# A change to a kernel

A Trainium2 kernel in raw Bass. Each change is traced through the code before it is run; then its result is given, and at the end why.

## The inputs

From the reference program:

~~~python
kernel_name = 'mk_adj_preln_d4_adj_64_9318b7'
~~~

The reference program's inputs, by name, type and shape:

~~~text
x: float32 [4096, 64]
adj: float32 [4096, 4096]
L0_gnn_t: float32 [1]
L1_gnn_W: float32 [2, 128, 64]
L2_gnn_weight: float32 [64, 64]
L2_gnn_bias: float32 [64]
L3_gnn_t: float32 [1]
L3_gnn_B: float32 [64, 64]
L3_gnn_W1: float32 [65, 256]
L3_gnn_b1: float32 [256]
L3_gnn_W2: float32 [256, 64]
L3_gnn_b2: float32 [64]
~~~

## The kernel

This version passes the check below. Parts that the changes do not touch are left out, as marked.

~~~python
from contextlib import ExitStack
import numpy as np
import concourse.bass as bass
from concourse import mybir
ALU = mybir.AluOpType
ACT = mybir.ActivationFunctionType
AX_X = mybir.AxisListType.X
F32 = mybir.dt.float32
F16 = mybir.dt.float16
BF16 = mybir.dt.bfloat16
U16 = mybir.dt.uint16
P = 128
N = 4096
D = 64
NT = N // P
W = 512
NC = N // W
TQ = 2
NQ = NT // TQ
BLK = TQ * W
CH = 4 * D
EPS = 1e-5
PRO_GROUPS = 4
SCRATCH = 1024
L0, L1A, L1B, L2, L3 = range(5)
SWEEPS = (L0, L1A, L1B, L3)
PAIRS = NQ // 2
PAIR = 2 * BLK
def cached_pairs(c):
    return (0, 4)
CACHE_SLOT = {}
for _c in range(NC):
    for _k in cached_pairs(_c):
        for _q in (2 * _k, 2 * _k + 1):
            CACHE_SLOT[_c, _q] = len(CACHE_SLOT)
NSLOTS = len(CACHE_SLOT)
MOST_CACHED = max(len(cached_pairs(_c)) for _c in range(NC))
def cached_before(c, i):
    return sum(len(cached_pairs(k)) > i for k in range(c))
def ch(p, c):
    return NC - 1 - c if p in (L1A, L2) else c
FIRST = {L0: (1, 0, 2, 3, 5, 4, 6, 7), L1A: (2, 3, 5, 0, 4, 6, 1, 7), L2: (1, 2, 3, 5, 0, 4, 6, 7)}
def pair_order(p, c):
    if c == 0 and p in FIRST:
        return FIRST[p]
    return tuple(range(PAIRS)) if p in (L0, L1A, L2) else tuple(range(PAIRS - 1, -1, -1))
def block_at(p, c, b):
    return 2 * pair_order(p, c)[b // 2] + b % 2
LAND = 5
IN_SLOT = {}
LOADS = {(_p, _c): [] for _p in range(5) for _c in range(NC)}
def assign_slots():
    held = [None] * LAND
    uses = [[] for _ in range(LAND)]
    last = [-1] * LAND
    came = [0] * LAND
    for p in range(5):
        for c in range(NC):
            order = pair_order(p, c)
            here = [(p * NC + c) * PAIRS + i for i in range(PAIRS)]
            for slot in range(LAND):
                if held[slot] and held[slot][0] == ch(p, c):
                    i = order.index(held[slot][1])
                    last[slot] = here[i]
                    uses[slot].append((p, c, i))
                    IN_SLOT[p, c, i] = (slot, came[slot])
            for i, k in enumerate(order):
                if (ch(p, c), 2 * k) in CACHE_SLOT or (p, c, i) in IN_SLOT:
                    continue
                slot = last.index(min(last))
                came[slot] += 1
                LOADS[p, c].append((k, slot, tuple(uses[slot])))
                held[slot], uses[slot], last[slot] = (ch(p, c), k), [(p, c, i)], here[i]
                IN_SLOT[p, c, i] = (slot, came[slot])
assign_slots()
SCALE = 4096.0
NEIGH = 100
BIT = 128.0
L2_UNSCALE = 2.0 ** (127 - NEIGH) / SCALE
COLS = {}
_at = 0
for _name, _n in (("hop0", P), ("hop1", P), ("l2w", P), ("bT", P), ("w1t", 2),
                  ("b1", 2), ("t", 1), ("bias", D), ("ident", P), ("join", D), ("full", 1),
                  ("w1", 256), ("w2", 2 * D), ("b2", D)):
    COLS[_name] = (_at, _at + _n)
    _at += _n
NCOLS = _at
LATE_FROM = COLS["w1"][0]
def sweep_no(p, c, i=NQ - 1):
    return NQ * (NC * SWEEPS.index(p) + c) + i
def nat_no(p, c, i=0):
    return {L0: c, L1A: 8 + c, L1B: 16 + 2 * c + i, L2: 32 + 2 * c + i, L3: 48 + c}[p]
def copied_no(p, c, i=0):
    return {L0: c, L1B: 8 + 2 * c + i, L2: 24 + c, L3: 32 + c}[p]
def tr_no(p, c):
    return {L0: c, L1A: 8 + c, L1B: 16 + c, L2: 24 + c}[p]
TOTALS = {L1A: (1, 2, 3, 4, 7, 9, 10, 11, 12, 15), L1B: (0, 5, 6, 8, 13, 14)}
def totals_at(p, c):
    return [b for b in range(NQ) if block_at(p, c, b) in TOTALS.get(p, ())]
def totalled_no(p, c, b):
    first, second = (TQ * len(TOTALS[k]) for k in (L1A, L1B))
    at = TQ * totals_at(p, c).index(b) + TQ
    return (first - 1) * c + at - 1 if p == L1A else (first - 1) * NC + second * c + at
def hop_no(p, c):
    return {L0: c, L1A: 8 + c}[p]
def tanh_no(p, c):
    return {L1A: c, L1B: 8 + c}[p]
def row_no(p, c):
    return {L0: c, L1B: 8 + c, L2: 16 + c, L3: 24 + c}[p]
def rows_in_no(p, c):
    return row_no(p, c) - NC
def norm_no(p, c):
    return PRO_GROUPS + row_no(p, c)
MASKS = 8
LEAD = 6
LAG = 3
COUNTS_FIRST = {8 + _i: (2 * _i, 2 * _i + 1) for _i in range(7)}
COUNTS_FIRST[NQ - 1] = (NQ - 2,)
WRING = 4
def evac_on_dve(c):
    return (10, 14) if c == 0 else (3, 13)
def tri_pair(n):
    return n % 2 if n < NQ else (n - NQ) % 3
def tri_before(n):
    earlier = [k for k in range(max(0, n - 3), n) if tri_pair(k) == tri_pair(n)]
    return earlier[-1] if earlier else None
LAST = P - 1
def mask_no(p, c, b):
    return (0 if p == L0 else NQ * NC) + NQ * c + b
def evac_no(c, b):
    on_dve = b in evac_on_dve(c)
    return sum((k in evac_on_dve(i)) == on_dve for i in range(c + 1) for k in range(b if i == c else NQ))
HT_PE = {L0: "turn", L1A: "turn", L1B: "turn", L2: 7}
HT_ACT = {L0: "turned", L1A: "turned", L1B: "turned", L2: 7}
ROWS_AT = 12
ROW_STAGES = {"rows": 4, "hidden": 2, "tanh0": 5, "tanh1": 6, "intra": 9}
ROW_STAGES_0 = {"rows": 11, "hidden": 9, "tanh0": 12, "tanh1": 13, "intra": 15}
STAGES_L0 = {0: 0, 1: 2, "part": 4, "stack": 6, 3: 7, 4: 9, "counts": 10, 5: 11, "weights": 12, 6: 13, 7: 15,
             "left": 16, "turn": 17, "turned": 17, "left out": 18, "hop": 19, "hopped": 20}
STAGES_L1A = {1: 2, "added": 4, "tanh": 6, "turn": 8, "turned": 9, "hop": 11, "hopped": 13}
STAGES_L2 = {0: 2, "join0": 4, "join1": 5, 4: 6, 5: 8, 6: 10, 7: 13, 8: 15}
STAGES_L1B = {1: 3, "added": 5, "tanh": 6, 3: 7, 4: 8, 5: 10, "turn": 12, "turned": 13, 6: 15, 7: 15}
QUICK = {L1A: {0: 0, 1: 1, 3: 1, 4: 1, 5: 1, 6: 2, 7: 5, "turn": 10, "turned": 10, "hop": 11, "hopped": 12, "part": 13,
               "stack": 14},
         L1B: {1: 1, "added": 2, "tanh": 3, "turn": 5, "turned": 5, "hop": 7, "hopped": 8},
         L2: {"tanh": 0, 4: 2, 5: 4, "turn": 8, "turned": 9, 6: 10, 7: 10, 8: 11,
              "row sums": 12},
         L3: {0: 0, 1: 1, 4: 3, 5: 5, 6: 6, 7: 8, 8: 10}}
def rows_by_sync(p, c):
    return p == L2 and c < NC - 1 or (p, c) == (L1B, NC - 1)
LEFT_L1A = {"counts": 3, "weights": 4, "left": 6, "left out": 8}
SUM_STAGES = {"sums": 3, "result": 7, "store": 11}
def stages_after(p, c, b, before, before2):
    def at_block(stages, e):
        return [(k, e) for k, at in stages.items() if at == b]
    if p != L0 and c == 0:
        found = at_block({k: at - NQ for k, at in STAGES_L0.items()}, before2) if p == L1A else []
        found += at_block(QUICK[p], before)
        if p == L3:
            found += at_block(ROW_STAGES_0, (p, c))
        return found + at_block({"rows": ROWS_AT}, (p, c)) if p == L1B else found
    if p == L3:
        return at_block(SUM_STAGES, before) + at_block(ROW_STAGES, (p, c))
    if p == L1B:
        found = at_block({8: 2}, before2) if before2 else []
        return found + at_block(STAGES_L1B, before) + at_block({"rows": ROWS_AT}, (p, c))
    stages = {L0: STAGES_L0, L1A: STAGES_L1A, L2: STAGES_L2}[p]
    found = at_block({k: at - NQ for k, at in stages.items()}, before2) if before2 else []
    found += at_block(stages, before) if before else []
    if p == L1A and c == 1:
        found += at_block(LEFT_L1A, (L0, NC - 1))
    return found
def early_stages(p, c, before, before2):
    if p == L2 and c == 0:
        return [(1, before), (8, before2)]
    return []
def last_stages(before):
    return [(k, before) for k in SUM_STAGES]
def sweep_steps(step, finish):
    for p in range(5):
        for c in range(NC):
            before = (p, c - 1) if c else ((p - 1, NC - 1) if p else None)
            before2 = (p, c - 2) if c > 1 else ((p - 1, NC - 2) if p and c == 0 else None)
            step(p, c, before, before2)
    finish((L3, NC - 1))
def gnn_kernel(nc, x_in, adj_in, left_in_d, wts_in, tri_in, out):
    x1_d = nc.dram_tensor("x1_rows", (P, NT * D), F32, kind="Internal").ap()
    x2_d = nc.dram_tensor("x2_rows", (P, NT * D), F32, kind="Internal").ap()
    x3_d = nc.dram_tensor("x3_rows", (P, NT * D), F32, kind="Internal").ap()
    left_d = nc.dram_tensor("left_weights", (NC, NT, W), U16, kind="Internal").ap()
    hT_d = nc.dram_tensor("rows_transposed", (NC, P, 2 * P), F32, kind="Internal").ap()
    counts_d = nc.dram_tensor("counts", (NC, NT, W), BF16, kind="Internal").ap()
    rows_from = {L1B: x1_d, L2: x2_d, L3: x3_d}
    rows_to = {L0: x1_d, L1B: x2_d, L2: x3_d, L3: out}
    with ExitStack() as ctx:
        def sb(name, shape, dt):
            return ctx.enter_context(nc.sbuf_tensor(name, shape, dt))
        def psum(name, shape, dt):
            return ctx.enter_context(nc.psum_tensor(name, shape, dt))
        def sem(name):
            return ctx.enter_context(nc.semaphore(name))
        cache = sb("cache", [P, NSLOTS * BLK], F32)
        land = sb("land", [P, LAND, PAIR], F32)
        X = [sb(f"X{i}", [P, NT * D], F32) for i in range(2)]
        uS = sb("uS", [P, MASKS * BLK], BF16)
        wS = sb("wS", [P, WRING * BLK], F16)
        wts = sb("wts", [P, LATE_FROM], F32)
        triA = sb("triA", [P, P], BF16)
        later = sb("later", [P, P], BF16)
        lowS = sb("lowS", [NT, 2 * W], U16)
        countS = sb("countS", [2 * NT, W], BF16)
        accS = sb("accS", [P, W], F32)
        rowsT = sb("rowsT", [P, 2 * P], F32)
        natS = sb("natS", [P, CH], F32)
        xin = sb("xin", [P, CH], F32)
        zS = sb("zS", [P, CH], F32)
        tS = sb("tS", [P, CH], F32)
        hS = sb("hS", [P, CH], F32)
        rowsum = sb("rowsum", [P, NT], F32)
        st = sb("st", [P, 16], F32)
        var = sb("var", [P, 8], F32)
        rstd = sb("rstd", [P, 8], F32)
        power = sb("power", [P, 8], F32)
        hbias = sb("hbias", [P, 2], F32)
        def totals(c):
            return uS[:, :].bitcast(F32)[:, c * W:(c + 1) * W]
        Z = wS[:, :].bitcast(F32)
        loS = later[0:NT, :].bitcast(F16)
        loadjS = lowS[:, :].bitcast(F32)
        partS = rowsT[:, :].bitcast(BF16)
        lomostS = partS[0:NT, :].bitcast(U16)
        loweightS = countS[NT:2 * NT, :].bitcast(U16)
        late_wts = wS[:, :].bitcast(F32)[:, 2 * W:2 * W + NCOLS - LATE_FROM]
        hidS = uS[:, :].bitcast(F32)[:, 0:2 * W]
        sideS = uS[:, :].bitcast(F32)[:, 2 * W:2 * W + 2 * CH]
        late_at = NSLOTS - 6
        pro = cache[:, late_at * BLK:(late_at + 2) * BLK]
        pro_sq = cache[:, (late_at + 2) * BLK:(late_at + 4) * BLK]
        tri_f = cache[:, (late_at + 4) * BLK:(late_at + 5) * BLK]
        x_all = X[1][:, :]
        pro_stats = tri_f[:, 2 * P:2 * P + 4 * NT]
        def pro_stat(k, g, n=1):
            return pro_stats[:, k * NT + g * 8:k * NT + (g + n) * 8]
        def pro_group(t, g, n=1):
            return t[:, g * 8 * D:(g + n) * 8 * D]
        accA = psum("accA", [P, 2, W], F32)
        work = psum("work", [P, 6, W], F32)
        spare, nat, tr = work[:, 0:4, :], work[:, 4, :], work[:, 5, :]
        sums_p = tr[:, CH:CH + NT]
        landed = [sem(f"landed{i}") for i in range(LAND)]
        cached_in = [sem(f"cached_in{i}") for i in range(MOST_CACHED)]
        wts_in_s, tri_in_s, late_wts_in = sem("wts_in"), sem("tri_in"), sem("late_wts_in")
        x_first_in, x_rest_in = sem("x_first_in"), sem("x_rest_in")
        swept = sem("swept")
        totalled, folded = sem("totalled"), sem("folded")
        sums_done, rowsum_ready = sem("sums_done"), sem("rowsum_ready")
        acc_evac = sem("acc_evac")
        nat_done, nat_evac, copy_used = sem("nat_done"), sem("nat_evac"), sem("copy_used")
        tr_done, tr_evac = sem("tr_done"), sem("tr_evac")
        h_ready = sem("h_ready")
        x_first, x_ready = sem("x_first"), sem("x_ready")
        hi_rows = sem("hi_rows")
        link = sem("link")
        const_ready = sem("const_ready")
        rows_in, rows_out = sem("rows_in"), sem("rows_out")
        rows_used, rows_ready = sem("rows_used"), sem("rows_ready")
        var_ready, rstd_ready = sem("var_ready"), sem("rstd_ready")
        mean_ready, centred = sem("mean_ready"), sem("centred")
        squared, scaled = sem("squared"), sem("scaled")
        power_ready, biased = sem("power_ready"), sem("biased")
        u_ready = sem("u_ready")
        counted, parts_out, stacked = sem("counted"), sem("parts_out"), sem("stacked")
        count_ready, counts_out = sem("count_ready"), sem("counts_out")
        hop_done, hop_evac, tanh_done = sem("hop_done"), sem("hop_evac"), sem("tanh_done")
        counts_in = [sem(f"counts_in{i}") for i in range(MASKS // 2)]
        left_adj, left_most, left_made, left_out = sem("left_adj"), sem("left_most"), sem("left_made"), sem("left_out")
        left_in = [sem(f"left_in{i}") for i in range(2)]
        hT_out = sem("hT_out")
        hT_in = [sem(f"hT_in{i}") for i in range(2)]
        left_rows = sem("left_rows")
        tri_done = sem("tri_done")
        w_ready, w_ready_dve, w_used, weighed = sem("w_ready"), sem("w_ready_dve"), sem("w_used"), sem("weighed")
        rows_centred, rows_squared, rows_scaled = sem("rows_centred"), sem("rows_squared"), sem("rows_scaled")
        side_step, side_ready = sem("side_step"), sem("side_ready")
        hidden_done, hidden_ready = sem("hidden_done"), sem("hidden_ready")
        intra_done = sem("intra_done")
        def wt(name, lo=0, hi=None, rows=(0, P)):
            a, b = COLS[name]
            of, at = (wts, 0) if a < LATE_FROM else (late_wts, LATE_FROM)
            return of[rows[0]:rows[1], a + lo - at:(b if hi is None else a + hi) - at]
        part_sums = wt("hop0")
        def tile(x, t):
            return x[:, t * D:(t + 1) * D]
        def chunk(x, c):
            return x[:, c * CH:(c + 1) * CH]
        def halves(c, lo):
            v = X[1][:, c * CH:(c + 1) * CH].bitcast(F16).rearrange("p (t w) -> p t w", w=2 * D)
            return v[:, :, lo:lo + D]
        def tile16(t):
            return X[1][:, t * D:(t + 1) * D].bitcast(F16)
        def block_of(p, c, b):
            what = (ch(p, c), block_at(p, c, b))
            if what in CACHE_SLOT:
                at = CACHE_SLOT[what]
                return cache[:, at * BLK:(at + 1) * BLK]
            at = (b % 2) * BLK
            return land[:, IN_SLOT[p, c, b // 2][0], at:at + BLK]
        def wait_landed(eng, p, c, b, first=False):
            k, q = ch(p, c), block_at(p, c, b)
            if (k, q) not in CACHE_SLOT:
                slot, came = IN_SLOT[p, c, b // 2]
                eng.wait_ge(landed[slot], 16 * came)
            elif p == L0 or first:
                i = cached_pairs(k).index(q // 2)
                eng.wait_ge(cached_in[i], 16 * (cached_before(k, i) + 1))
        def masks(b):
            return uS[:, (b % MASKS) * BLK:(b % MASKS + 1) * BLK]
        def weights(b):
            return wS[:, (b % WRING) * BLK:(b % WRING + 1) * BLK]
        def left_weights(c):
            return lowS[:, (c % 2) * W:(c % 2 + 1) * W]
        def rows_t(j):
            return rowsT[:, j * P:(j + 1) * P]
        def hidden_rows(c):
            return wS[:, (c % 2) * BLK:(c % 2 + 1) * BLK].bitcast(F32)[:, 0:2 * P]
        def nat_pair(j):
            return nat[:, 0:CH].rearrange("p (k j d) -> p j k d", k=2, j=2)[:, j]
        def hop_out(i):
            return spare[:, 2:4, 0:2 * P].rearrange("p b (t y d) -> p y b t d", y=2, d=D)[:, i]
        def nat_of(p, c):
            return accA[:, c % 2, :] if p == L2 else nat
        def tr_of(p, c):
            return (accA[:, c % 2, CH:2 * CH] if p == L2 else tr[:, 0:CH])
        def rows4(t):
            return t[:, 0:CH].rearrange("p (t d) -> p t d", d=D)
        def spread(col):
            return col.rearrange("p (t o) -> p t o", o=1).to_broadcast([P, col.shape[1], D])
        def over_tiles(name):
            return wt(name).rearrange("p (o d) -> p o d", o=1).to_broadcast([P, 4, D])
        def weights_out(eng, ops, c, b):
            n = NQ * c + b
# ... lines 342 to 352 left out
        def counts_of(g):
            c, k = g // PAIRS, pair_order(L2, g // PAIRS)[g % PAIRS]
            at = (2 * g) % MASKS * BLK
            return (uS[LAST:P, at:at + 2 * BLK].rearrange("o (t w) -> o t w", w=W),
                    counts_d[ch(L2, c), 4 * k:4 * k + 4, :].rearrange("(o t) w -> o t w", o=1))
        def rows_load(eng, p, c):
            made = {L1B: L0, L2: L1B, L3: L2}[p]
            if c or p != L1B:
                last = (p, c - 1) if c else (made, NC - 1)
                if last[0] == L3:
                    eng.wait_ge(side_ready, last[1] + 1)
                else:
                    eng.wait_ge(copy_used, copied_no(*last) + 1)
            eng.wait_ge(rows_out, 16 * (row_no(made, ch(made, ch(p, c))) + 1))
            eng.dma_start(xin[:, :], chunk(rows_from[p], ch(p, c))).then_inc(rows_in, 16)
        def rows_store(eng, p, c):
            if p == L0:
                eng.wait_ge(rows_ready, c + 1)
            elif p == L1B:
                eng.wait_ge(copy_used, copied_no(p, c) + 1)
            else:
                eng.wait_ge(nat_evac, nat_no(p, c) + 1)
            eng.dma_start(chunk(rows_to[p], ch(p, c)), zS[:, :]).then_inc(rows_out, 16)
        block = ctx.enter_context(nc.Block())
        @block.sync
        def _(sp):
# ... lines 379 to 382 left out
            def counts_for(g):
                sp.wait_ge(folded, 4 * g + 4)
                sp.dma_start(*counts_of(g)).then_inc(counts_in[g % (MASKS // 2)], 16)
            def left_adjacency(c):
                if c:
                    sp.wait_ge(left_made, c)
                sp.dma_start(loadjS, left_in_d[:, c * W:(c + 1) * W]).then_inc(left_adj, 16)
            def left_over(c):
                if c >= 2:
                    sp.wait_ge(weighed, c - 1)
                sp.dma_start(left_weights(c), left_d[ch(L2, c)]).then_inc(left_in[c % 2], 16)
            def left_rows_of(c):
                sp.wait_ge(copy_used, copied_no(L1B, c, 1) + 1)
                for t in range(4 * c, 4 * c + 4):
                    sp.dma_start(loS[t:t + 1, :], tile16(t)[LAST:P, :]).then_inc(left_rows, 16)
            def keep_rows(c):
                sp.wait_ge(tr_evac, tr_no(L2, c) + 1)
                sp.dma_start(hT_d[ch(L2, c)], rowsT[:, :]).then_inc(hT_out, 16)
            def rows_back(c):
                sp.wait_ge(hT_out, 16 * (ch(L2, c) + 1))
                if c < 3:
                    sp.wait_ge(w_used, NQ * NC - WRING + c % 2 + 1)
                else:
                    sp.wait_ge(hidden_done, c - 1)
                sp.dma_start(hidden_rows(c), hT_d[c]).then_inc(hT_in[c % 2], 16)
            def after_masks(g):
                if issued["keep"] < NC - 2 and g >= PAIRS * (issued["keep"] + 2) + 2:
                    keep_rows(issued["keep"])
                    issued["keep"] += 1
                if issued["left"] < NC and g >= PAIRS * (issued["left"] - 1) + 3:
                    left_over(issued["left"])
                    issued["left"] += 1
                if issued["left rows"] < NC and g >= LEFT_ROWS_AT[issued["left rows"]]:
                    left_rows_of(issued["left rows"])
                    issued["left rows"] += 1
            LEFT_ROWS_AT = {NC - 3: 1, NC - 2: 3, NC - 1: 7}
# ... lines 419 to 466 left out
            def rows_of(p, c, k):
                at = (ch(p, c) * PAIRS + k) * P
                return adj_in[at:at + P, :]
            def keep_pair(c, k):
                i = cached_pairs(c).index(k)
                at = CACHE_SLOT[c, 2 * k]
                if at >= late_at:
                    sp.wait_ge(swept, sweep_no(L0, 0) + 1)
                    sp.wait_ge(const_ready, 1)
                if c:
                    sp.wait_ge(cached_in[i], 16 * cached_before(c, i))
                sp.dma_start(cache[:, at * BLK:(at + 2) * BLK], rows_of(L0, c, k)).then_inc(cached_in[i], 16)
            def load(p, c, k):
                slot, uses = {what[0]: what[1:] for what in LOADS[p, c]}[k]
                for pp, pc, i in uses:
                    if pp != L2:
                        sp.wait_ge(swept, sweep_no(pp, pc, 2 * i + 1) + 1)
                    if pp in (L0, L2):
                        sp.wait_ge(u_ready, mask_no(pp, pc, 2 * i + 1) + 1)
                    for b in (2 * i, 2 * i + 1):
                        if b in totals_at(pp, pc):
                            sp.wait_ge(totalled, totalled_no(pp, pc, b))
                sp.dma_start(land[:, slot, :], rows_of(p, c, k)).then_inc(landed[slot], 16)
            sweep_steps(step, lambda before: None)
        @block.gpsimd
        def _(pool):
            def inverse_root(number, ntile, out=rstd, of=var):
                pool.wait_ge(var_ready, number + 1)
                nc.gpsimd.tensor_tensor(out[:, 0:ntile], of[:, 0:ntile], power[:, 0:ntile], ALU.pow)\
                    .then_inc(rstd_ready, 1)
            def layernorm(p, c):
                m = row_no(p, c)
                pool.wait_ge(rows_centred, m + 1)
                nc.gpsimd.tensor_tensor(hS[:, :], tS[:, :], tS[:, :], ALU.mult).then_inc(rows_squared, 1)
                inverse_root(norm_no(p, c), 4)
                pool.wait_ge(rstd_ready, norm_no(p, c) + 1)
                nc.gpsimd.tensor_tensor(rows4(tS), rows4(tS), spread(rstd[:, 0:4]), ALU.mult).then_inc(rows_scaled, 1)
            def side(c):
# ... lines 505 to 508 left out
                pool.wait_ge(rows_in, (rows_in_no(L3, c) + 1) * 16)
                pool.wait_ge(rowsum_ready, 1)
                nc.gpsimd.tensor_tensor(rows4(out), rows4(chunk(X[0], c)), spread(rowsum[:, c * 4:(c + 1) * 4]),
                                        ALU.mult).then_inc(side_step, 1)
# ... lines 513 to 518 left out
            def split_rows(c):
                hi, lo = halves(c, 0), halves(c, D)
                pool.wait_ge(nat_evac, nat_no(L1B, c, 1) + 1)
                nc.gpsimd.tensor_copy(hi, rows4(natS)).then_inc(hi_rows, 1)
                pool.wait_ge(hi_rows, c + 1)
                nc.gpsimd.tensor_tensor(lo, rows4(natS), hi, ALU.subtract).then_inc(copy_used, 1)
            def step(p, c, before, before2):
                if before and before[0] in (L0, L1B, L2):
                    if before[0] == L2:
                        pool.wait_ge(rows_in, (rows_in_no(*before) + 1) * 16)
                        nc.gpsimd.tensor_tensor(rows4(xin), rows4(xin), over_tiles("bias"), ALU.add).then_inc(biased, 1)
                    layernorm(*before)
                    if before[0] == L1B:
                        split_rows(before[1])
                if p == L3:
                    side(c)
# ... lines 535 to 546 left out
        def _(act):
            def rows_transposed(p, c):
                nc.scalar.activation(rowsT[:, :], tr_of(p, c), ACT.Copy).then_inc(tr_evac, 1)
            def epilogue(at, e):
# ... lines 551 to 553 left out
                if at == {L0: 0, L2: 0, L3: "sums"}.get(p, 1):
                    if p == L2:
                        act.wait_ge(weighed, c + 1)
                    elif p == L3:
                        act.wait_ge(intra_done, c + 1)
                        act.wait_ge(swept, sweep_no(p, c) + 1)
# ... lines 560 to 626 left out
            def main(p, c, b):
                if p == L2 and b not in evac_on_dve(c):
                    weights_out(act, nc.scalar, c, b)
                if p == L2 and b % 2:
                    counts_for((NQ * c + b) // 2 + MASKS // 2)
            def counts_for(g):
                if g < PAIRS * NC:
                    act.wait_ge(tri_done, 2 * (g - MASKS // 2) + 2)
                    act.dma_start(*counts_of(g)).then_inc(counts_in[g % (MASKS // 2)], 16)
            def step(p, c, before, before2):
                for k, e in early_stages(p, c, before, before2):
                    epilogue(k, e)
                for b in range(NQ):
                    main(p, c, b)
                    for k, e in stages_after(p, c, b, before, before2):
                        epilogue(k, e)
            def finish(before):
                for k, e in last_stages(before):
                    epilogue(k, e)
                act.wait_ge(rows_out, 16 * 4 * NC)
# ... lines 647 to 655 left out
        def _(dve):
            class Links:
                def __init__(self):
                    self.n = 0
                def __call__(self, ins):
                    ins.then_inc(link, 1)
                    self.n += 1
                    dve.wait_ge(link, self.n)
            L = Links()
            def centre(z, t, ntile):
                zv, tv = (a.rearrange("p (t d) -> p t d", d=D) for a in (z, t))
                L(nc.vector.tensor_reduce(st[:, 0:ntile], zv, AX_X, ALU.add))
                return nc.vector.scalar_tensor_tensor(out=tv, in0=spread(st[:, 0:ntile]), scalar=-1.0 / D, in1=zv,
                                                      op0=ALU.mult, op1=ALU.add)
            def variance(s0, ntile):
                L(nc.vector.tensor_reduce(st[:, 8:8 + ntile], s0.rearrange("p (t d) -> p t d", d=D), AX_X, ALU.add))
                nc.vector.tensor_scalar(var[:, 0:ntile], st[:, 8:8 + ntile], D * EPS, None, ALU.add)\
                    .then_inc(var_ready, 1)
            def centre_rows(z):
                centre(z, tS[:, :], 4).then_inc(rows_centred, 1)
            def variance_rows(p, c):
                dve.wait_ge(rows_squared, row_no(p, c) + 1)
                variance(hS[:, :], 4)
            def norm_rows(p, c, to):
                dve.wait_ge(rows_scaled, row_no(p, c) + 1)
                nc.vector.tensor_scalar(to, tS[:, :], 0.0, float(np.sqrt(D)), ALU.max, ALU.mult).then_inc(h_ready, 1)
            def epilogue(at, e):
                p, c = e
                def hop_added():
                    if tanh_no(p, c):
                        dve.wait_ge(tanh_done, tanh_no(p, c))
                    dve.wait_ge(nat_done, nat_no(p, c, 0) + 1)
                    dve.wait_ge(hop_evac, 2 * hop_no(p - 1, ch(p - 1, ch(p, c))) + 2)
                    nc.vector.tensor_tensor(tS[:, :], chunk(Z, ch(p, c)), nat[:, 0:CH], ALU.add).then_inc(nat_evac, 1)
# ... lines 690 to 694 left out
                def sums_in():
                    dve.wait_ge(nat_evac, nat_no(p, c, 0) + 1)
                def rows_in_sbuf():
                    dve.wait_ge(rows_in, (rows_in_no(p, c) + 1) * 16)
                def rows_written():
                    if k:
                        dve.wait_ge(rows_out, k * 16)
                if p == L0:
# ... lines 703 to 731 left out
                    if at == "left":
# ... lines 733 to 736 left out
                        nc.vector.scalar_tensor_tensor(out=loweightS, in0=loadjS, scalar=0.0, in1=lomostS,
                                                       op0=ALU.not_equal, op1=ALU.mult).then_inc(left_made, 1)
                elif p in (L1B, L2):
                    at = at - 1 if p == L2 and isinstance(at, int) else at
                    if at == "added":
                        hop_added()
                    if at == "row sums":
                        dve.wait_ge(sums_done, 1)
                        nc.vector.tensor_scalar(rowsum[:, :], sums_p, -1.0, None, ALU.mult).then_inc(rowsum_ready, 1)
                    if at == 3:
                        rows_in_sbuf()
# ... lines 748 to 793 left out
            def fold_totals(c):
                dve.wait_ge(totalled, totalled_no(L1B, c, totals_at(L1B, c)[-1]))
                dve.wait_ge(tanh_done, tanh_no(L1A, NC - 1) + 1)
                for h in range(2):
                    at = (2 * c + h) * 8
                    L(nc.vector.transpose(tS[:, :], totals(c)[:, h * CH:(h + 1) * CH]))
                    nc.vector.tensor_reduce(part_sums[:, at:at + 8], tS[:, :].rearrange("p (n k) -> p n k", k=NT), AX_X,
                                            ALU.add).then_inc(folded, 1)
                    dve.wait_ge(folded, 2 * c + h + 1)
            def mask(p, c, b):
                n = NQ * c + b
                wait_landed(dve, p, c, b)
                if n >= MASKS:
                    dve.wait_ge(counted if p == L0 else tri_done, n - MASKS + 1)
                elif p == L2:
                    dve.wait_ge(folded, 2 * b + 2)
                rows = P if p == L0 else LAST
                nc.vector.tensor_scalar(masks(b)[0:rows, :], block_of(p, c, b)[0:rows, :], 0.0, None, ALU.not_equal)\
                    .then_inc(u_ready, 1)
# ... lines 813 to 818 left out
                    for b in range(2, 4):
                        mask(p, c, b)
                    epilogue(3, before)
                    for b in range(4, LEAD):
                        mask(p, c, b)
                for k, e in early_stages(p, c, before, before2):
                    epilogue(k, e)
                for b in range(NQ):
                    main(p, c, b)
                    for k, e in stages_after(p, c, b, before, before2):
                        epilogue(k, e)
            def finish(before):
                for k, e in last_stages(before):
                    epilogue(k, e)
            t, s0 = pro_group(pro, 0), pro_group(pro_sq, 0)
            dve.wait_ge(x_first_in, 16)
            L(centre(pro_group(x_all, 0), t, 8))
            L(nc.vector.tensor_tensor(s0, t, t, ALU.mult))
            variance(s0, 8)
            dve.wait_ge(x_rest_in, 16)
            L(nc.vector.tensor_reduce(pro_stat(0, 1, PRO_GROUPS - 1),
                                      pro_group(x_all, 1, PRO_GROUPS - 1).rearrange("p (t d) -> p t d", d=D), AX_X,
                                      ALU.add))
            nc.vector.tensor_scalar(pro_stat(1, 1, PRO_GROUPS - 1), pro_stat(0, 1, PRO_GROUPS - 1), -1.0 / D, None,
                                    ALU.mult).then_inc(mean_ready, 1)
            dve.wait_ge(rstd_ready, 1)
            tv = t.rearrange("p (t d) -> p t d", d=D)
            L(nc.vector.tensor_tensor(tv, tv, spread(rstd[:, 0:8]), ALU.mult))
            nc.vector.tensor_scalar(pro_group(X[0], 0), t, 0.0, float(np.sqrt(D)), ALU.max, ALU.mult).then_inc(x_first, 1)
            for b in range(2):
                mask(L0, 0, b)
            for g in range(1, PRO_GROUPS):
                dve.wait_ge(squared, g)
                L(nc.vector.tensor_reduce(pro_stat(0, g), pro_group(pro_sq, g).rearrange("p (t d) -> p t d", d=D), AX_X,
                                          ALU.add))
                nc.vector.tensor_scalar(pro_stat(2, g), pro_stat(0, g), D * EPS, None, ALU.add).then_inc(var_ready, 1)
            for g in range(1, PRO_GROUPS):
                t = pro_group(pro, g).rearrange("p (t d) -> p t d", d=D)
                dve.wait_ge(rstd_ready, g + 1)
                nc.vector.tensor_tensor(t, t, spread(pro_stat(3, g)), ALU.mult).then_inc(scaled, 1)
                if g < PRO_GROUPS - 1:
                    mask(L0, 0, g + 1)
            dve.wait_ge(wts_in_s, 16)
            dve.wait_ge(tri_in_s, 16)
            nc.vector.tensor_copy(triA[:, :], tri_f[:, 0:P])
            nc.vector.tensor_copy(later[:, :], tri_f[:, P:2 * P])
            nc.vector.scalar_tensor_tensor(out=hbias[:, :], in0=wt("w1t"), scalar=wt("t"), in1=wt("b1"),
                                           op0=ALU.mult, op1=ALU.add).then_inc(const_ready, 1)
            sweep_steps(step, finish)
        @block.tensor
        def _(pe):
            def nat_free(n):
                if n:
                    pe.wait_ge(nat_evac, n)
            def tr_free(n):
                if n:
                    pe.wait_ge(tr_evac, n)
            def transposed(of):
                for j in (0, 2, 1, 3):
                    half = (j // 2) * D
                    last = nc.tensor.matmul(tr[half:half + D, (j % 2) * P:(j % 2 + 1) * P], of(j), wt("ident"),
                                            start=True, stop=True)
                last.then_inc(tr_done, 1)
            def pieces(tiles):
                return [(j, j * P + h * D, slice(h * D, h * D + D)) for j in range(tiles) for h in range(2)]
            def epilogue(at, e):
                p, c = e
                if p == L2 and at in ("join0", "join1") or p == L2 and c == NC - 1 and at == 1:
                    parts = {"join0": (0, 1), "join1": (2, 3)}.get(at, (0, 1, 2, 3))
                    if at != "join1":
                        nat_free(nat_no(p, c, 0))
                        pe.wait_ge(acc_evac, NC * p + c + 1)
                    for j in parts:
                        last = nc.tensor.transpose(nat_of(p, c)[:, j * P:(j + 1) * P], accS[:, j * P:(j + 1) * P],
                                                   wt("ident"))
                    if at != "join0":
                        last.then_inc(nat_done, 1)
                if p != L2 and at == ("sums" if p == L3 else 1):
                    nat_free(nat_no(p, c, 0))
                    pe.wait_ge(acc_evac, NC * p + c + 1)
                    for j, at, half in pieces(4):
                        last = nc.tensor.matmul(nat[half, j * D:(j + 1) * D], accS[:, at:at + D], wt("join"),
                                                start=True, stop=True)
                    last.then_inc(nat_done, 1)
                if at == HT_PE.get(p, None):
                    tr_free(tr_no(p, c))
                    if p == L1A:
                        pe.wait_ge(tanh_done, tanh_no(p, c) + 1)
                    else:
                        pe.wait_ge(h_ready, row_no(p, c) + 1)
                    if p == L2:
                        for i in range(2):
                            last = nc.tensor.transpose(tr_of(p, c)[:, i * P:(i + 1) * P], hS[:, i * P:(i + 1) * P], wt("ident"))
                        last.then_inc(tr_done, 1)
                    else:
                        transposed(lambda j: tile(hS, j))
                if at == {L1B: 6, L2: 8}.get(p):
                    nat_free(nat_no(p, c, 1))
                    pe.wait_ge(tr_evac, tr_no(p, c) + 1)
                    if p == L2:
                        for i in range(2):
                            last = nc.tensor.matmul(nat_of(p, c)[:, i * P:(i + 1) * P], rows_t(i), wt("bT"), start=True, stop=True)
                    else:
                        for j, at, half in pieces(2):
                            last = nc.tensor.matmul(nat_pair(j)[half], rowsT[:, at:at + D], wt("l2w"),
                                                    start=True, stop=True)
                    last.then_inc(nat_done, 1)
                if at == "hop":
                    pe.wait_ge(tr_evac, tr_no(p, c) + 1)
                    if hop_no(p, c):
                        pe.wait_ge(hop_evac, 2 * hop_no(p, c))
                    for t in (0, 2, 1, 3):
                        half = (t // 2 * D, t // 2 * D + D)
                        last = nc.tensor.matmul(spare[:, 2 + t // 2, t % 2 * P:(t % 2 + 1) * P],
                                                rows_t(t % 2)[half[0]:half[1], :],
                                                wt("hop0" if p == L0 else "hop1", rows=half), start=True, stop=True)
                    last.then_inc(hop_done, 1)
                if at == "row sums":
                    pe.wait_ge(folded, 2 * NC)
                    for g in range(4):
                        for k in range(2):
                            last = nc.tensor.matmul(sums_p[g * NT:(g + 1) * NT, :], wt("join", k * NT, (k + 1) * NT),
                                                    part_sums[:, g::4], start=(k == 0), stop=(k == 1))
                    last.then_inc(sums_done, 1)
                if at == "stack":
                    pe.wait_ge(parts_out, c + 1)
                    nc.tensor.matmul(spare[0:NT, c % 2, :], later[:, 3 * NT:4 * NT], partS[:, :],
                                     start=True, stop=True).then_inc(stacked, 1)
                if at == "hidden":
                    if c:
                        pe.wait_ge(hT_in[c % 2], 16 * ((c + 1) // 2))
                        pe.wait_ge(hidden_ready, 2 * c)
                    else:
                        pe.wait_ge(tr_evac, tr_no(L2, NC - 1) + 1)
                        pe.wait_ge(late_wts_in, 16)
                    of = hidden_rows(c) if c else rowsT
                    for h in range(2):
                        for k in range(2):
                            half = (k * D, (k + 1) * D)
                            last = nc.tensor.matmul(spare[:, 2 * h + k, 0:W // 2], wt("w1", h * P, (h + 1) * P, half),
                                                    of[half[0]:half[1], :], start=True, stop=True)
                    last.then_inc(hidden_done, 1)
                if at == "intra":
                    pe.wait_ge(hidden_ready, 2 * c + 2)
                    for h in range(2):
                        last = nc.tensor.matmul(accA[h * D:(h + 1) * D, c % 2, :], wt("w2", h * D, (h + 1) * D),
                                                hidS[:, h * W:(h + 1) * W], start=False, stop=(c == 0))
                    last.then_inc(intra_done, 1)
            def rows_ready_for(p, part):
                if p == L0:
                    if part < 2:
                        pe.wait_ge(x_first, 1)
                    else:
                        pe.wait_ge(x_ready, part // 2)
                elif p in (L1A, L1B):
                    pe.wait_ge(hop_evac, 2 * hop_no(p - 1, ch(p - 1, part)) + 1)
                else:
                    pe.wait_ge(nat_evac, nat_no(L2, ch(L2, part), 1) + 1)
            def main(p, c, b, before):
                if p == L2:
                    triangle(c, b)
                    if b >= LAG:
                        weigh(c, b - LAG)
                    elif c:
                        weigh(c - 1, NQ - LAG + b)
                    return
                wait_landed(pe, p, c, b)
                q = block_at(p, c, b)
                if c == 0 and b % 2 == 0:
                    rows_ready_for(p, q // 2)
                of = block_of(p, c, b)
                for k in range(TQ):
                    last = nc.tensor.matmul(accA[k * D:(k + 1) * D, c % 2, :], tile(X[p % 2], TQ * q + k),
                                            of[:, k * W:(k + 1) * W], start=(b == 0), stop=(b == NQ - 1 and (p, c) != (L3, 0)))
                last.then_inc(swept, 1)
                if p == L0 and c == 0:
                    for k in COUNTS_FIRST.get(b, ()):
                        count(c, k)
                elif p == L0:
                    count(c - (b == 0), (b - 1) % NQ)
            def count(c, b):
                if (c, b) == (0, 0):
                    pe.wait_ge(const_ready, 1)
                pe.wait_ge(u_ready, mask_no(L0, c, b) + 1)
                if b == 0 and c >= 2:
                    pe.wait_ge(count_ready, c - 1)
                for k in range(TQ):
                    t = TQ * block_at(L0, c, b) + k
                    last = nc.tensor.matmul(spare[k * D:(k + 1) * D, c % 2, :], later[:, NT - t:NT - t + D],
                                            masks(b)[:, k * W:(k + 1) * W], start=(b == 0), stop=(b == NQ - 1))
                last.then_inc(counted, 1)
            def weights_ready(n):
                c, b = n // NQ, n % NQ
                pe.wait_ge(w_ready_dve if b in evac_on_dve(c) else w_ready, evac_no(c, b) + 1)
            def triangle(c, b):
                n, g = NQ * c + b, PAIRS * c + b // 2
                pe.wait_ge(u_ready, mask_no(L2, c, b) + 1)
                pe.wait_ge(counts_in[g % (MASKS // 2)], 16 * (g // (MASKS // 2) + 1))
                if tri_before(n) is not None:
                    weights_ready(tri_before(n))
                for k in range(TQ):
                    last = nc.tensor.matmul(work[:, 2 * tri_pair(n) + k, :], triA[:, :], masks(b)[:, k * W:(k + 1) * W],
                                            start=True, stop=True)
                last.then_inc(tri_done, 1)
            def weigh(c, b):
                n, q = NQ * c + b, block_at(L2, c, b)
                weights_ready(n)
                if c == 0 and b % 2 == 0:
                    pe.wait_ge(copy_used, copied_no(L1B, q // 2, 1) + 1)
                if c >= 2 and b == 0:
                    pe.wait_ge(nat_evac, nat_no(L2, c - 2, 1) + 1)
                for k in range(TQ):
                    last = nc.tensor.matmul(accA[:, c % 2, :], tile16(TQ * q + k),
                                            weights(n)[:, k * W:(k + 1) * W].bitcast(BF16),
                                            start=(b == 0 and k == 0), stop=False)
                last.then_inc(w_used, 1)
                if b == NQ - 1:
                    pe.wait_ge(left_in[c % 2], 16 * (c // 2 + 1))
                    if c == 0:
                        pe.wait_ge(left_rows, 16 * NT)
                    nc.tensor.matmul(accA[:, c % 2, :], loS, left_weights(c).bitcast(BF16),
                                     start=False, stop=True).then_inc(weighed, 1)
            def step(p, c, before, before2):
                for k, e in early_stages(p, c, before, before2):
                    epilogue(k, e)
                s = NC * p + c
                if p == L1A and c == 0:
                    count(NC - 1, NQ - 1)
                if p == L2 and c == 0:
                    pe.wait_ge(count_ready, NC)
                    pe.wait_ge(hop_evac, 2 * hop_no(L1A, NC - 1) + 2)
                if s >= 2:
                    pe.wait_ge(acc_evac, s - 1)
                if p == L3 and c == 0:
                    for b in range(NQ - LAG, NQ):
                        weigh(before[1], b)
                if p == L3 and c < 2:
                    pe.wait_ge(nat_evac, nat_no(L2, NC - 2 + c, 1) + 1)
                for b in range(NQ):
                    main(p, c, b, before)
                    for k, e in stages_after(p, c, b, before, before2):
                        epilogue(k, e)
            def finish(before):
                for k, e in last_stages(before):
                    epilogue(k, e)
            pe.wait_ge(wts_in_s, 16)
            sweep_steps(step, finish)
def kernel(x, adj, L0_gnn_t, L1_gnn_W, L2_gnn_weight, L2_gnn_bias, L3_gnn_t, L3_gnn_B, L3_gnn_W1,
           L3_gnn_b1, L3_gnn_W2, L3_gnn_b2):
    import concourse.bacc as bacc
    from concourse.bass_utils import run_bass_kernel_spmd
    def host(a):
        return np.asarray(a)
    x_rows = np.ascontiguousarray(host(x).reshape(NT, P, D).transpose(1, 0, 2)).reshape(P, NT * D)
    blocks = np.ascontiguousarray(host(adj).reshape(NC, W, PAIRS, 2 * TQ, P).transpose(0, 2, 4, 3, 1))
    blocks = blocks.reshape(NC * PAIRS * P, PAIR)
    left = np.ascontiguousarray(host(adj)[:, LAST::P].T)
    wts = np.zeros((P, NCOLS), np.float32)
    def put(name, a):
        lo, hi = COLS[name]
        wts[0:a.shape[0], lo:hi] = a
    def put_twice(name, a):
        lo, hi = COLS[name]
        for h in range(2):
            wts[h * D:(h + 1) * D, lo:hi] = a
    def put_diagonal(name, a):
        lo, hi = COLS[name]
        for h in range(2):
            wts[h * D:(h + 1) * D, lo + h * D:lo + (h + 1) * D] = a
    for k in range(2):
        put_twice(f"hop{k}", np.concatenate([host(L1_gnn_W)[k, 0:D], host(L1_gnn_W)[k, D:2 * D]], 1))
    put_diagonal("l2w", host(L2_gnn_weight))
    put_diagonal("bT", host(L3_gnn_B).T)
    put_twice("w1", host(L3_gnn_W1)[0:D])
    put("w2", host(L3_gnn_W2).reshape(2, P, D).transpose(1, 0, 2).reshape(P, 2 * D))
    put("w1t", host(L3_gnn_W1)[D].reshape(2, P).T)
    put("b1", host(L3_gnn_b1).reshape(2, P).T)
    put("t", np.broadcast_to(host(L3_gnn_t).reshape(1, 1), (P, 1)))
    put("bias", np.broadcast_to(host(L2_gnn_bias).reshape(1, D), (P, D)))
    put("b2", np.broadcast_to(host(L3_gnn_b2).reshape(1, D), (P, D)))
    put("ident", np.eye(P, dtype=np.float32))
    eye = np.eye(D, dtype=np.float32)
    put("join", np.concatenate([eye, eye], 0))
    put("full", np.full((P, 1), (NEIGH + 1) * BIT, np.float32))
    i, j = np.arange(P)[:, None], np.arange(P)[None, :]
    tri = np.zeros((P, 2 * P), np.float32)
    tri[:, 0:P] = np.where(i > j, -BIT, np.where(i == j, NEIGH * BIT, 0.0))
    tri[:, LAST] = 0.0
    tri[:, P:P + NT] = 1.0
    tri[LAST, P + NT] = 1.0
    tri[:, P + 3 * NT:P + 4 * NT] = np.tile(np.eye(NT, dtype=np.float32), (P // NT, 1))
    nc = bacc.Bacc("TRN2", target_bir_lowering=False, num_devices=1, dynamic_dma_scratch_size=SCRATCH)
    arrays = {"x_rows": x_rows, "adj_blocks": blocks, "adj_left": left, "weights": wts, "triangles": tri}
    args = [nc.dram_tensor(n, a.shape, mybir.dt.from_np(a.dtype), kind="ExternalInput").ap()
            for n, a in arrays.items()]
    out = nc.dram_tensor("out_rows", (P, NT * D), F32, kind="ExternalOutput").ap()
    gnn_kernel(nc, *args, out)
    r = run_bass_kernel_spmd(nc, [arrays], core_ids=[0])
    got = r.results[0]["out_rows"]
    return np.ascontiguousarray(got.reshape(P, NT, D).transpose(1, 0, 2)).reshape(N, D)
~~~

## The check

Each version is built for the chip and then run in the instruction-level simulator with its race detector on. The run must end, and the outputs must be finite and agree with the reference within bounds. A version can fail by a data race, a semaphore race, a deadlock, NaN or inf, wrong values, a read of memory that it has not written, or a refusal by the build. The simulator fills memory that was never written with NaN and refuses most reads of bytes that still belong to an earlier tile.

## Change 1, to the kernel above

~~~diff
--- before.py
+++ after.py
@@ -118,7 +118,7 @@
 COUNTS_FIRST[NQ - 1] = (NQ - 2,)
 WRING = 4
 def evac_on_dve(c):
-    return (10, 14) if c == 0 else (3, 13)
+    return (3, 13) if c else ()
 def tri_pair(n):
     return n % 2 if n < NQ else (n - NQ) % 3
 def tri_before(n):
@@ -138,7 +138,7 @@
 STAGES_L0 = {0: 0, 1: 2, "part": 4, "stack": 6, 3: 7, 4: 9, "counts": 10, 5: 11, "weights": 12, 6: 13, 7: 15,
              "left": 16, "turn": 17, "turned": 17, "left out": 18, "hop": 19, "hopped": 20}
 STAGES_L1A = {1: 2, "added": 4, "tanh": 6, "turn": 8, "turned": 9, "hop": 11, "hopped": 13}
-STAGES_L2 = {0: 2, "join0": 4, "join1": 5, 4: 6, 5: 8, 6: 10, 7: 13, 8: 15}
+STAGES_L2 = {0: 2, "join0": 4, "join1": 5, 4: 5, 5: 7, 6: 9, 7: 13, 8: 15}
 STAGES_L1B = {1: 3, "added": 5, "tanh": 6, 3: 7, 4: 8, 5: 10, "turn": 12, "turned": 13, 6: 15, 7: 15}
 QUICK = {L1A: {0: 0, 1: 1, 3: 1, 4: 1, 5: 1, 6: 2, 7: 5, "turn": 10, "turned": 10, "hop": 11, "hopped": 12, "part": 13,
                "stack": 14},
~~~

### Trace

1. Hunk 1: `evac_on_dve` changes from `(10, 14) if c == 0 else (3, 13)` to an empty tuple for c = 0, with (3, 13) kept for c ≥ 1. It touches the engine of `weights_out`, `evac_no`, `w_ready`, `w_ready_dve`, the `wS` ring and the PSUM pairs in `work`.
Hunk 2: `STAGES_L2` moves stages 4, 5, 6 from blocks 6, 8, 10 to 5, 7, 9. It touches DVE's row normalisation, `xin`, `zS`, `tS`, `hS`, `rows_centred`, `var_ready` and `h_ready`.

2. Do the counts of hunk 1 stay consistent? In c = 0 every `on_dve` is False, so `evac_no(0, b)` = b and ACT supplies all 16. At c = 1, b = 3, DVE's first evacuation has number 0 and PE waits `w_ready_dve` ≥ 1. At c = 1, b = 0, ACT's number is 16 and PE waits ≥ 17. At c = 7, b = 13, DVE's number is 13, the last of fourteen. ACT's `main` and PE's `weights_ready` use the same function. The body of `weights_out` is partly left out, but the producer and consumer formulas visible here agree.

3. Does moving stage 4 close a cycle? `STAGES_L2` acts in L2 steps with c ≥ 1. At block 5 "join1" stands before 4 in the dict. PE reaches join1 after `triangle(c, 5)` and `weigh(c, 2)`. These need mask 5, issued ahead by `LEAD = 6`, and weights 2 from ACT. `tri_before` for b = 5 is b = 2, also ACT. DVE's b = 3 evacuation lies before its block-5 stage. Thus DVE can wait for join1 without PE needing a later DVE operation in the printed lines.

4. What about stages 5 and 6? Pool does `layernorm(*before)` once per step. It waits `rows_centred`, then `var_ready`, and supplies `rows_squared` and `rows_scaled`. DVE's order 4, 5, 6 is kept, with 7 still at block 13. PE's transpose waits `h_ready`, so the shift moves time and leaves that chain's order. The DVE stage bodies are partly left out.

5. Which orders disappeared with DVE's evacuations at 10 and 14? PE uses `tri_pair(n) = n % 2` for n < 16, occupying work banks 0 to 3. From n = 16 it uses three pairs. n = 16 has pair 0 and predecessor 14, n = 17 has pair 1 and predecessor 15, and n = 18 has pair 2 with no predecessor among 15, 16, 17 (pairs 1, 0, 1). `triangle(1, 2)` therefore writes work banks 4 and 5 with no `weights_ready` wait.

6. Bank 5 is `tr`, and `sums_p = tr[:, CH:CH + NT]`. In L2, c = 0, `QUICK[L2]` places "row sums" after block 12. PE writes `sums_p` and increments `sums_done`. DVE waits for it and executes `nc.vector.tensor_scalar(rowsum[:, :], sums_p, ...)`, which increments `rowsum_ready`. The next use of bank 5 by PE is n = 18. Which wait puts that write after DVE's read?

7. Before the change, n = 16 called `weights_ready(14)`, i.e. `w_ready_dve` ≥ 2. DVE issued evacuation 14 at block 14, after its row-sums stage at 12, so PE at n = 16 was ordered behind it. Now the same call waits on ACT's `w_ready` ≥ 15, which carries nothing from DVE's row-sums read.

8. Does the mask wait replace it? DVE starts six masks ahead: 0 to 5 precede the loop, so block 12 issues mask 18. The exact `main` line is left out, but `LEAD` and the prelude loop fix this count. `main` precedes the stages, so `u_ready` for 18 is incremented before row sums at the same block. On PE, mask 19, after the read, is demanded only by `triangle(1, 3)`.

9. Other waits before n = 18: `counts_in[1]` for g = 9 comes from an ACT DMA behind `tri_done`, `acc_evac` ≥ 24 concerns L1B's last sweep, `copy_used` for `weigh(0, 13)` and `weigh(0, 14)` comes from Pool's split after `nat_evac` of stage 8, at block 11. All precede or bypass the block-12 read. `rowsum_ready` is waited for in Pool's `side`, in L3, too late.

10. Is bank 4 exposed too? Stage 8 of (L1B, 7) sits at block 11, where ACT reads `nat`, and ACT's evacuation 14 comes after it, so PE's `weights_ready(14)` at n = 16 follows that read. That bank closes; bank 5 does not.

11. Both accesses cover the same partitions of bank 5, with PE writing all 512 columns and DVE reading `CH` onward. The Trainium skill's PSUM page states that a TensorE write and a VectorE read in one bank and quadrant are not arbitrated and raise a collision. PE needs five more blocks before n = 18, so timing may separate them, yet no printed semaphore orders them.

12. Counts and the stage shift raise no hang. The finding is the lost PSUM order between DVE's row-sums read and PE's `triangle(1, 2)`, missing on every schedule. The residual doubt is an ACT wait in the omitted lines. A data race is forecast.

Verdict before the run: it fails with a data race (chance of passing: 10 in 100).

### Result

The version failed with a data race.

~~~text
PsumBankConflict: PSUM bank conflict (core 0): PE WRITE(work) and the earlier DVE READ(work) both use PSUM bank 7, partitions 0-31, and nothing orders them: the earlier instruction is DVE instruction #609 and engine PE is only synchronized with DVE instructions through #608.
Prior Instruction I-3760 : DVE TensorScalarPtr wait:S[sums_done]>=1 out=[dt.float32@rowsum_set:[[32, 128], [1, 32]]] in=[dt.float32@work_set+2816:[[3072, 128], [1, 32]], -1] op0=AluOpType.mult reverse0=False op1=AluOpType.bypass reverse1=False apply_transpose=False is_tensor_scalar_addr=False is_scalar_tensor_tensor=False is_tensor_tensor_scan=False negate_second_output=False  update:S[rowsum_ready]++1
Current Instruction I-6498 :  PE Matmult out=[dt.float32@work_set+2560:[[3072, 128], [1, 512]]] in=[dt.bfloat16@uS_set+2560:[[8192, 128], [1, 512]], dt.bfloat16@triA_set:[[128, 128], [1, 128]]] start_tensor_calc=True stop_tensor_calc=True tile_size=(128, 128) tile_position=(0, 0)  update:S[tri_done]++1
~~~

## Trying a fix

Steps 6 to 9 found it. DVE instruction #609 reads `sums_p` at `work` offset 2816. PE's write at offset 2560, from `uS` 2560, is `triangle(1, 2)` with k = 1. Both touch PSUM bank 7, which is `work` bank 5; PE knows DVE only through #608.

~~~diff
--- before.py
+++ after.py
@@ -1017,4 +1017,6 @@
                 if tri_before(n) is not None:
                     weights_ready(tri_before(n))
+                elif tri_pair(n) == 2:
+                    pe.wait_ge(rowsum_ready, 1)
                 for k in range(TQ):
                     last = nc.tensor.matmul(work[:, 2 * tri_pair(n) + k, :], triA[:, :], masks(b)[:, k * W:(k + 1) * W],
~~~

The new branch runs only at n = 18, the first use of pair 2, and waits for the read's own increment. Row sums precede it in both the PE and DVE streams, and DVE's mask 18 needs only tri_done 11 and its landed pair, so no cycle appears. The count is 1, produced once. No space changes. The remaining risk is a second fault from the moved stages 4, 5, 6, whose bodies are partly left out. Chance of passing: 87 in 100.

The patched version passed the check.

The run confirms that PE's wait for `rowsum_ready` ≥ 1 orders n = 18 behind the read. It was not run on a chip. The patch cures the fault and keeps both hunks, which no run tested apart. It gives up one overlap: the wait stands before both matmuls, so the bank 4 write (k = 0) also waits. No other printed place needs the same mend.

## Why change 1 failed

Two engines that use one PSUM bank and quadrant need an order between them. The rule comes from the message and from the Trainium skill's page "PSUM — Partial Sum Buffer". That page says the chip does not arbitrate and that colliding reads return wrong data, so the hazard is real there. Whether the two accesses would overlap in time was not run. Before the change, `weights_ready(14)` at n = 16 likely supplied the order through DVE's queue.

The trace in hindsight. The forecast was right, by the right cause. Steps 5 to 8 decided it. Step 9 has a false detail: "`copy_used` for `weigh(0, 13)`". The wait stands under `b % 2 == 0`, so 13 has none; 14 has it, at value 24. The finding is unaffected. Steps 7, 8 and 10 rest partly on left-out `main` or `epilogue` lines. The result settles the doubt in step 12 about an unseen ACT wait: none orders the pair. The message does not name step 10's bank 4. The patched version passed, so neither the new counts nor the moved stages hid a second fault that the check finds.

To carry over. When an evacuation moves to another engine, list what else its semaphore wait ordered through the old engine's queue, especially for a PSUM bank whose first reuse has no predecessor wait of its own.
